# A change to a kernel

A Trainium2 kernel in Tile. Each change is traced through the code before it is run; then its result is given, and at the end why.

## The inputs

The reference program's inputs, by name, type and shape:

~~~text
L0_attn_X: float32 [2, 2048, 512]
L0_attn_ln_g: float32 [512]
L0_attn_ln_b: float32 [512]
L0_attn_Wq: float32 [512, 512]
L0_attn_bq: float32 [512]
L0_attn_Wk: float32 [512, 512]
L0_attn_bk: float32 [512]
L0_attn_Wv: float32 [512, 512]
L0_attn_bv: float32 [512]
L0_attn_Wo: float32 [512, 512]
L0_attn_bo: float32 [512]
L0_ffn_gate_up_packed: int32 [2816, 64]
L0_ffn_gate_up_scales: float16 [4, 2816]
L0_ffn_down_packed: int32 [512, 176]
L0_ffn_down_scales: float16 [11, 512]
~~~

## The kernel

This version passes the check below. Parts that the changes do not touch are left out, as marked.

~~~python
import math
from contextlib import ExitStack
from itertools import accumulate
import concourse.bass as bass
import concourse.tile as tile
from concourse import mybir
from concourse.masks import make_identity
from concourse._compat import with_exitstack
F32 = mybir.dt.float32
F32R = mybir.dt.float32r
F16 = mybir.dt.float16
BF16 = mybir.dt.bfloat16
FP8 = mybir.dt.float8e4
I32 = mybir.dt.int32
AF = mybir.ActivationFunctionType
ALU = mybir.AluOpType
AX = mybir.AxisListType
PSUM = bass.MemoryType.PSUM
DRAM = bass.MemoryType.DRAM
P = 128
D = 512
TB = 512
NB, S = 2, 2048
NT = NB * S
NBLK = NT // TB
NH, DH = 16, 32
NHG = 4
I = 1408
NIT = I // P
NOT = 2 * NIT
NG = D // P
LN_EPS = 1e-5
RMS_EPS = 1e-6
NEG = -1e30
NJ = S // TB
FIRST_A = 5
@with_exitstack
def macaron(ctx, tc, x, ln_g, ln_b, Wq, bq, Wk, bk, Wv, bv, Wo, bo,
# ... lines 39 to 41 left out
    outf = out.rearrange("b s d -> (b s) d")
    const = ctx.enter_context(tc.tile_pool(name="const", bufs=1))
    dram = ctx.enter_context(tc.tile_pool(name="dram", bufs=1, space=DRAM))
    sb = ctx.enter_context(tc.tile_pool(name="sb", bufs=1))
    x1_d = dram.tile([NT, D], F32, name="x1_d")
    wd_d = dram.tile([(NIT + 1) // 2, P, 4, D], F32, name="wd_d")
    q_d = dram.tile([NB, NH, 96, S], F32, name="q_d")
    k_d = dram.tile([NB, NH, 98, S], F32, name="k_d")
    v_d = dram.tile([NT, D], F32, name="v_d")
    rec_d = dram.tile([NB * NHG * NJ, 4, TB], F32, name="rec_d")
    av_d = dram.tile([2, D, NT], F32, name="av_d")
    SLOTS = dict(kt=6, u=10, ea=2, eh=3, ex=2)
    def quad(tag, name, dt=F32R):
        return sb.tile([P, 4, TB], dt, name=name, tag=tag, bufs=SLOTS[tag])
    def duo(tag, name, dt=F32):
        return sb.tile([P, 2, TB], dt, name=name, tag=tag, bufs=SLOTS[tag])
    def small(shape, name, dt=F32, bufs=4):
        return sb.tile(shape, dt, name=name, tag=name, bufs=bufs)
    def scratch(name):
        return sb.tile([P, 2, P], F32, name=name, tag="scratch", bufs=1)
    def row(src):
        t = sb.tile([P, D], F32, name="row", tag="row", bufs=1)
        nc.sync.dma_start(out=t, in_=src.rearrange("(o d) -> o d", o=1).broadcast_to([P, D]))
        return t
    ident = const.tile([P, P], F32, name="ident")
    make_identity(nc, ident)
    ident_b = const.tile([P, P], BF16, name="ident_b")
    make_identity(nc, ident_b)
    ones32 = const.tile([P, DH], F32, name="ones32")
    nc.vector.memset(ones32, 1.0)
    mhalf = const.tile([P, 1], F32, name="mhalf")
    nc.vector.memset(mhalf, -0.5)
    mask_qk = const.tile([P, TB], BF16, name="mask_qk")
# ... lines 75 to 77 left out
    mask_kq = const.tile([P, P], BF16, name="mask_kq")
    nc.vector.memset(mask_kq, 0.0)
    nc.gpsimd.affine_select(out=mask_kq, in_=mask_kq, pattern=[[1, P]], base=0,
                            channel_multiplier=-1, compare_op=ALU.is_ge, fill=NEG)
    v_gu = const.tile([P, NG, 2 * I], F32R, name="v_gu")
    s_gu = const.tile([P, NOT, NG], F32, name="s_gu")
    s_dn = const.tile([P, 4, NIT], F32, name="s_dn")
    prev = {}
    nosync = mybir.DependencyInfo(mybir.DependencyClass.NoSync, mybir.DependencyReason.DATA)
    def pin(eng, bi):
        if eng in prev:
            tc.add_manual_dep(bi.ins, prev[eng].name, nosync, reason="order")
        prev[eng] = bi.ins
    def mm(ps, lhsT, rhs, start, stop):
        pin('pe', nc.tensor.matmul(out=ps, lhsT=lhsT, rhs=rhs, start=start, stop=stop))
    def tr(ps, src, idn):
        pin('pe', nc.tensor.transpose(ps, src, idn))
    def load(out, in_):
        bi = nc.sync.dma_start(out=out, in_=in_)
        if 'pe' in prev:
            tc.add_manual_dep(bi.ins, prev['pe'].name, nosync, reason="slot")
    def run_all(gen):
        for _ in gen:
            pass
    def unpack(w4, t1, t2, by):
        shl, shr, band, bor = (ALU.logical_shift_left, ALU.logical_shift_right,
                               ALU.bitwise_and, ALU.bitwise_or)
        _, t, g, _ = w4.shape
# ... lines 106 to 117 left out
    def dequant(pp, wd, ready, after_first):
        W = sb.tile([P, 2048], I32, name="W", tag="u", bufs=SLOTS["u"])
        Wd = sb.tile([P, 2048], I32, name="Wd", tag="u", bufs=SLOTS["u"])
        tmp = sb.tile([P, 2048], I32, name="tmp", tag="u", bufs=SLOTS["u"])
        hf = sb.tile([P, 4096], F16, name="hf", tag="u", bufs=SLOTS["u"])
        sc = sb.tile([P, 4096], F16, name="sc", tag="u", bufs=SLOTS["u"])[:NG, :2 * I]
        scp = sb.tile([P, 4096], F16, name="scp", tag="u", bufs=SLOTS["u"])[:NG, :2 * I]
# ... lines 125 to 131 left out
        def load_w(a, b):
            for part in range(2):
                for h in range(2):
                    o = part * NIT
                    nc.sync.dma_start(out=w[64 * h:64 * h + 64, o + a:o + b],
                                      in_=src[h][:, o + a:o + b])
# ... lines 138 to 147 left out
        pss = pp.tile([P, 1024], F16, name="pss", tag="mm")
# ... lines 149 to 151 left out
        for c, its in enumerate(chunks):
# ... lines 153 to 158 left out
            if c == 0:
                yield
                psd = pp.tile([P, 1024], F16, name="psd", tag="mm")
# ... lines 162 to 170 left out
            for k, it in enumerate(its):
                for part in range(2):
                    pt = pp.tile([P, 4, P], F32, name="pt", tag="mm")
# ... lines 174 to 178 left out
                pt = pp.tile([P, 4, P], F32, name="pt", tag="mm")
# ... lines 180 to 193 left out
    def ln_scale(xs, double):
        st = small([P, 6], "st")
        nc.vector.bn_stats(st, xs)
        mv = small([P, 2], "mv")
        nc.vector.bn_aggr(mv, st)
        var = mv[:, 1:2]
        ve = small([P, 1], "ve")
        nc.vector.tensor_scalar(ve, var, LN_EPS, None, ALU.add)
        r1 = small([P, 1], "r1")
        nc.gpsimd.tensor_tensor(r1, ve, mhalf, ALU.pow)
        if not double:
            return mv, r1
        v2 = small([P, 1], "v2")
        nc.vector.tensor_tensor(v2, r1, r1, ALU.mult)
        nc.vector.tensor_scalar(v2, v2, var, LN_EPS, ALU.mult, ALU.add)
        r2 = small([P, 1], "r2")
        nc.gpsimd.tensor_tensor(r2, v2, mhalf, ALU.pow)
        nc.vector.tensor_tensor(r2, r2, r1, ALU.mult)
        return mv, r2
    def prep(ps, xs, res, tag="u", affine=None, before=None, last=False):
        hi, lo = quad(tag, "xhi"), quad(tag, "xlo")
        res += [hi, lo]
        xns = []
        def norm(s):
            x_ = xs(s)
            mv, r = ln_scale(x_, affine is not None)
            if affine is not None:
                xn = dst = srcv = x_
            else:
                if s % 2 == 0:
                    xns.append(duo("ex", "xn"))
                xn = xns[s // 2][:, s % 2, :]
                dst = xn.rearrange("p (g h b) -> p g h b", g=NG, h=2)
                srcv = x_.rearrange("p (g b h) -> p g h b", g=NG, h=2)
            nc.vector.tensor_scalar(dst, srcv, mv[:, 0:1], r, ALU.subtract, ALU.mult)
            return xn
        def trans(s, xn):
            c = slice(s * P, (s + 1) * P)
            pt = ps()
            pt = pt.rearrange("p (g t) -> p g t", t=P)
            for g in range(NG):
                tr(pt[:, g, :], xn[:, g * P:(g + 1) * P], ident)
                if g < NG - 1:
                    yield
            src = pt
            if affine is not None:
                gT, bT = affine
                src = xn.rearrange("p (g t) -> p g t", t=P)
                for g in range(NG):
                    nc.vector.tensor_scalar(src[:, g, :], pt[:, g, :], gT[:, g:g + 1],
                                            bT[:, g:g + 1], ALU.mult, ALU.add)
            nc.scalar.activation(hi[:, :, c], src, AF.Copy)
            eng = nc.vector if affine is None else nc.gpsimd
            eng.tensor_tensor(lo[:, :, c], src, hi[:, :, c].bitcast(F32), ALU.subtract)
            yield
        ready = []
        for s in range(4):
            if before is not None:
                yield from before(s)
            ready.append((s, norm(s)))
            yield
            if not last and s >= 2:
                yield from trans(*ready.pop(0))
        for r in ready:
            yield from trans(*r)
    def filler(gen, total, slots, start=0):
        state = [gen, -start, 0]
        def step(all_=False):
            state[1] += 1
            while state[0] is not None and (all_ or state[2] * (slots - start) < total * state[1]):
                state[2] += 1
                try:
                    next(state[0])
                except StopIteration:
                    state[0] = None
        return step
    def blk(t, b, s):
        return t[b * TB + s * P:b * TB + (s + 1) * P, :]
    def load_x(src, b):
        xt = quad("u", "xt", F32)
        for s in range(4):
            load(xt[:, s, :], blk(src, b, s))
        return xt
    LAG = 2
    AFTER = 12
    X_AT = 32
    X7_AT = 24
    QS = 8
    QS0 = 4
    EW = nc.gpsimd
    EV = nc.vector
    WSLOT = 84, 60
    X0_AT = 28
    DN_SPLIT = (2, 1, 2, 1, 2, 1, 2, 1)
    def ffn_stream(pp, pd, wd, blocks, first, dst, fill, weights=None, after=None):
        pend = []
        def down(b, it, hp, xt, dn):
            wh, wl = (wd[it // 2][:, 2 * (it % 2) + i, :] for i in range(2))
            for s in range(4):
                c = slice(s * P, (s + 1) * P)
                if it == 0:
                    dn.append(pd.tile([P, D], F32, name=f"dn{s}", tag=f"dn{s}"))
                mm(dn[s], hp[:, 0, c], wh, it == 0, False)
                yield
                mm(dn[s], hp[:, 0, c], wl, False, False)
                yield
                mm(dn[s], hp[:, 1, c], wh, False, it == NIT - 1)
                if it == NIT - 1:
                    ss = small([P, 1], "ss")
                    sq = scratch("sq").rearrange("p a b -> p (a b)").bitcast(BF16)
                    nc.scalar.activation(sq, dn[s], AF.Square, accum_out=ss)
                    nc.vector.tensor_scalar(ss, ss, 4.0 / D, 4.0 * RMS_EPS, ALU.mult, ALU.add)
                    rr = small([P, 1], "rr")
                    nc.gpsimd.tensor_tensor(rr, ss, mhalf, ALU.pow)
                    nc.vector.scalar_tensor_tensor(xt[:, s, :], in0=dn[s], scalar=rr,
                                                   in1=xt[:, s, :], op0=ALU.mult, op1=ALU.add)
                    nc.sync.dma_start(out=blk(dst, b, s), in_=xt[:, s, :])
                yield
        def advance(n):
            for _ in range(n):
                if next(pend[0], 1) == 1:
                    pend.pop(0)
                    return
        cur = first
        for b in blocks:
            xt, hi, lo = cur
            step, nxt = fill(b)
            dn = []
            for it in range(NIT):
                a = duo("ea", "a")
                drain = len(pend) >= LAG
                for part in range(2):
                    ot = it + part * NIT
                    acc = a[:, part, :]
                    for g in range(NG):
                        if weights and b == blocks[0]:
                            weights(it, 4 * part + g)
                        pg = pp.tile([P, TB], F32, name="pg", tag="mm")
                        w = v_gu[:, g, ot * P:(ot + 1) * P]
                        mm(pg, w, hi[:, g, :], True, False)
                        mm(pg, w, lo[:, g, :], False, True)
                        sg = s_gu[:, ot, g:g + 1]
                        if g == 0:
                            nc.scalar.activation(acc, pg, AF.Copy, scale=sg)
                        else:
                            nc.vector.scalar_tensor_tensor(acc, in0=pg, scalar=sg, in1=acc,
                                                           op0=ALU.mult, op1=ALU.add)
                        if drain:
                            advance(DN_SPLIT[4 * part + g])
                        step()
                    if part == 0:
                        nc.scalar.activation(acc, acc, AF.Silu)
                if drain:
                    assert next(pend[0], 1) == 1
                    pend.pop(0)
                h = a[:, 1, :]
                nc.gpsimd.tensor_tensor(h, a[:, 0, :], h, ALU.mult)
                hp = duo("eh", "hp", F32R)
                nc.scalar.activation(hp[:, 0, :], h, AF.Copy)
                nc.gpsimd.tensor_tensor(hp[:, 1, :], h, hp[:, 0, :].bitcast(F32), ALU.subtract)
                pend.append(down(b, it, hp, xt, dn))
            step(True)
            cur = nxt
        for g in pend:
            run_all(g)
            if after:
                for _ in range(AFTER):
                    next(after(cur))
        return cur
    gT, bT, bqT, bkT = (const.tile([P, NG], F32, name=n) for n in ("gT", "bT", "bqT", "bkT"))
    wd = [quad("kt", f"wd{i}") for i in range((NIT + 1) // 2)]
    ws = []
    def load_weight(W, eng, res, tag="u", raw_tag="u"):
        raw = quad(raw_tag, "raw", F32)
        load(raw, W.rearrange("(g p) d -> p g d", p=P))
        yield
        hi, lo = quad(tag, "whi"), quad(tag, "wlo")
        res.append((hi, lo))
        for g in range(NG):
            nc.scalar.activation(hi[:, g], raw[:, g], AF.Copy)
            eng.tensor_tensor(lo[:, g], raw[:, g], hi[:, g].bitcast(F32), ALU.subtract)
            yield
    def normed_x1(b):
        x_ = []
        for s in range(4):
            if s % 2 == 0:
                x_.append(duo("ex", "x1"))
            load(x_[-1][:, s % 2, :], blk(x1_d, b, s))
        return lambda s: x_[s // 2][:, s % 2, :]
    def qkv(b, hi, lo, new):
        bb, t0 = b // NJ, (b % NJ) * TB
        def three(ps, L, R):
            k = 0
            for x_, y_ in ((0, 0), (0, 1), (1, 0)):
                for g in range(NG):
                    mm(ps, L[x_](g), R[y_](g), k == 0, k == 3 * NG - 1)
                    k += 1
                    yield
        for w, bias in enumerate((bqT, bkT)):
            for f in range(4):
                ps = new()
                yield from three(ps, [lambda g, W=W: W[:, g, f * P:(f + 1) * P] for W in ws[w]],
                                 [lambda g, X=X: X[:, g, :] for X in (hi, lo)])
                q2 = duo("eh", "q2", F32R)
                qh, ql = q2[:, 0, :], q2[:, 1, :]
                nc.scalar.activation(qh, ps, AF.Identity, bias=bias[:, f:f + 1])
                nc.vector.scalar_tensor_tensor(ql, in0=ps, scalar=bias[:, f:f + 1],
                                               in1=qh.bitcast(F32), op0=ALU.add,
                                               op1=ALU.subtract)
                dst = (q_d, k_d)[w][bb, 4 * f:4 * f + 4, :, t0:t0 + TB]
                for src, r in ((qh, 0), (ql, 1), (qh, 2)) if w == 0 else \
                        ((qh, 0), (qh, 1), (ql, 2)):
                    nc.sync.dma_start(out=dst[:, 32 * r:32 * r + 32, :], in_=src.bitcast(F32))
        for s in range(4):
            ps = new()
            yield from three(ps, [lambda g, X=X: X[:, g, s * P:(s + 1) * P] for X in (hi, lo)],
                             [lambda g, W=W: W[:, g, :] for W in ws[2]])
            if s % 2 == 0:
                vt = duo("ea", "vt")
            nc.vector.tensor_tensor(vt[:, s % 2, :], ps, bvb, ALU.add)
            nc.sync.dma_start(out=blk(v_d, b, s), in_=vt[:, s % 2, :])
    blk0, x1_1, wv = [], [], []
    with tc.tile_pool(name="pp1", bufs=4, space=PSUM) as pp, \
            tc.tile_pool(name="pd1", bufs=1, space=PSUM) as pd:
        def ps1():
            return pp.tile([P, TB], F32, name="ps", tag="mm")
        def normed_x(b, nxt):
            if not nxt:
                nxt.append(load_x(xf, b))
            yield
            yield from prep(ps1, lambda s: nxt[0][:, s, :], nxt)
        def first_x1(x_, nxt):
            yield
            yield from prep(ps1, x_, nxt, affine=(gT, bT))
            x1_1.append(normed_x1(1))
            wv.append(load_weight(Wv, EV, ws, "u", "kt"))
            next(wv[0])
            yield
        def both(*fs):
            def step(all_=False):
                for f in fs:
                    f(all_)
            return step
        def fill1(b):
            nxt = []
            if b == 4:
                ones = duo("ea", "ones")
                nc.gpsimd.memset(ones, 1.0)
                for c in range(4):
                    nc.sync.dma_start(
                        out=k_d[:, :, 96:98, c * TB:(c + 1) * TB].rearrange("b h r t -> (b h) r t"),
                        in_=ones[:NB * NH])
            if 0 < b < NBLK - 1:
                nxt.append(load_x(xf, b + 1))
            step = filler(normed_x(b + 1, nxt), 21, 84, X_AT if b else X0_AT) \
                if b < NBLK - 1 else filler(first_x1(normed_x1(0), nxt), 22, 84, X7_AT)
            if b < NBLK - 2:
                return step, nxt
            w = filler(load_weight(Wq if b == NBLK - 2 else Wk, EW, ws), 5, *WSLOT)
            return both(w, step), nxt
        first = []
        ready = [0]
        dq = dequant(pp, wd, ready, lambda: first.append(load_x(xf, 0)))
        next(dq)
        for t, src in ((gT, ln_g), (bT, ln_b), (bqT, bq), (bkT, bk)):
            nc.sync.dma_start(out=t, in_=src.rearrange("(g p) -> p g", p=P))
        bvb = row(bv)
        run_all(prep(ps1, lambda s: first[0][:, s, :], first))
        def weights(it, slot):
            while ready[0] <= it:
                next(dq)
            if slot % 2 and ready[0] < min(it + 3, NIT):
                next(dq)
        def after1(halves):
            if not blk0:
                blk0.append(qkv(0, *halves, ps1))
                run_all(wv[0])
            return blk0[0]
        first = ffn_stream(pp, pd, wd, range(NBLK), first, x1_d, fill1, weights, after1)
        run_all(dq)
    scale = 1.0 / math.sqrt(DH)
    steps = [(b, hg, j) for b in range(NB) for hg in range(NHG) for j in range(NJ)]
    EARLY = 2
    ktiles, vtiles, qtiles = {}, {}, {}
    def load_qk(i):
        b, hg, j = steps[i]
        for tiles, src, tag in ((ktiles, k_d, "kt"), (qtiles, q_d, "kt" if i < EARLY else "u")):
            n = src.shape[2]
            t = quad(tag, "k" if src is k_d else "q")[:98]
            load(t[:n].bitcast(F32), src[b, 4 * hg:4 * hg + 4, :, j * TB:(j + 1) * TB]
                 .rearrange("h r t -> r h t"))
            tiles[steps[i]] = t
    def load_v(b, hg, i):
        t = sb.tile([P, 8, P], F32, name="v", tag="eh", bufs=SLOTS["eh"])
        load(t, v_d[b * S + i * 8 * P:b * S + (i + 1) * 8 * P, hg * P:(hg + 1) * P]
             .rearrange("(k p) d -> p k d", p=P))
        vtiles[b, hg, i] = t
    at = dict(pe=0.0, dve=0.0, act=0.0, pool=0.0)
    free = dict(pa=[0.0] * 3, st=[0.0] * 3)
    mode = [0]
    def spend(eng, cost, ready=0.0):
        at[eng] = max(at[eng], ready) + cost
        return at[eng]
    def pe_spend(cost, ready=0.0, tiled=False):
        if mode[0] and not tiled:
            cost += 87
        mode[0] = tiled
        return spend('pe', cost, ready)
    def ring(name, t):
        free[name] = free[name][1:] + [t]
    SUMS = {4: "0ppp", 8: "0ppdpppp", 12: "0ppdppddpppp", 16: "0ppdppddppdppppe"}
    LASTSUM = "0ddpddpddpddpddp"
    PRO_AT = 14
    DEN_LAG = 3
    MARGIN = 0.13
    AHEAD = 2
    RAMP = 0.2
    SLACK = 0.03
    def a_cost(w):
        return 65 + w * 1.04
    def st_cost(k, n):
        return 4 * max(min(TB, P * (n - k)), 256) / 2.4
    def pv_cost(k, n):
        return 87 + min(TB, P * (n - k)) / 0.6 * (1 + (SUMS[n][k] == 'd' and k > 0 and SUMS[n][k - 1] != 'd'))
    def share(costs):
        t = list(accumulate(costs, initial=0))
        return [x / t[-1] for x in t], t[-1]
    fa, ta = share(sum(4 * a_cost(P * (qs + 1)) + 4 * j * a_cost(TB) for qs in range(4))
                   for j in range(NJ))
    fb, tb = share(sum(st_cost(k, n) + pv_cost(k, n) for k in range(n))
                   for n in range(4, 4 * NJ + 4, 4))
    lead = max(fa[j + 1] - fb[j] for j in range(NJ)) + MARGIN
    def target(x):
        if x >= fb[NJ - 1]:
            return x + lead
        j = max(j for j in range(NJ - 1) if fb[j] <= x)
        y = [fa[j + 1] + RAMP, fa[j + 2] + RAMP]
        return min(y[0] + (y[1] - y[0]) * (x - fb[j]) / (fb[j + 1] - fb[j]), x + lead)
    psums = ctx.enter_context(ExitStack())
    psA = psums.enter_context(tc.tile_pool(name="psA", bufs=3, space=PSUM))
    def pass_a():
        todo = []
        cost = 0
        for i, (b, hg, j) in enumerate(steps):
            if EARLY < i + 1 < len(steps):
                load_qk(i + 1)
            qt = qtiles[b, hg, j]
            mx = small([P, 16, NJ], "mx", bufs=2)
            for h in range(4):
                for qs in range(4):
                    lq = qt[0:96, h, qs * P:(qs + 1) * P]
                    for c in range(j + 1):
                        w = TB if c < j else (qs + 1) * P
                        m = max(w, 256)
                        yield cost, free['pa'][0]
                        cost = a_cost(w)
                        pa = psA.tile([P, TB], F32, name="pa", tag="pa")
                        mm(pa[:, :m], lq, ktiles[b, hg, c][0:96, h, :m], True, True)
                        t = pe_spend(m / 2.4 + 3, free['pa'][0])
                        ring('pa', spend('dve', cost, t + 200) + 60)
                        mo = mx[:, 4 * h + qs, c:c + 1]
                        if c < j:
                            pin('dve', nc.vector.tensor_reduce(mo, pa, AX.X, ALU.max))
                        else:
                            pin('dve', nc.vector.tensor_tensor_reduce(
                                out=pa[:, :w], in0=pa[:, :w], in1=mask_qk[:, TB - w:],
                                scale=1.0, scalar=2 * NEG, op0=ALU.add, op1=ALU.max,
                                accum_out=mo))
                        if todo and next(todo[0], 1) == 1:
                            todo.pop(0)
            todo.append(put_max(qt, mx, j + 1))
        for g in todo:
            run_all(g)
    def put_max(qt, mx, nch):
        yield
        m = mx[:, :, 0]
        if nch > 1:
            m = small([P, 16], "m", bufs=2)
            pin('dve', nc.vector.tensor_reduce(m, mx[:, :, :nch], AX.X, ALU.max))
        for _ in range(4):
            yield
        pm = psA.tile([P, TB], F32, name="pm", tag="pa")
        tr(pm[0:16, 0:P], m, ident)
        ring('pa', pe_spend(110, free['pa'][0]) + 420)
        t = scratch("mm")[0:16].bitcast(F32R)
        ml, mh = t[:, 0, :], t[:, 1, :]
        mf = ml.bitcast(F32)
        pin('act', nc.scalar.activation(mf, pm[0:16, 0:P], AF.Copy, scale=-1.0))
        pin('act', nc.scalar.activation(mh, mf, AF.Copy))
        spend('act', 320, at['pe'] + 200)
        yield
        yield
        pin('dve', nc.vector.tensor_tensor(ml, mf, mh.bitcast(F32), ALU.subtract))
        spend('dve', 150)
        for r, t in ((96, mh), (97, ml)):
            nc.sync.dma_start(out=qt[r:r + 1].bitcast(F32)
                              .rearrange("o h (s q) -> o (h s) q", q=P),
                              in_=t.bitcast(F32))
    with tc.tile_pool(name="pp2", bufs=5, space=PSUM) as pp:
        def ps2():
            return pp.tile([P, TB], F32, name="ps", tag="mm")
        ga, ra = pass_a(), None
        cur = first
        slot = [0]
        pa_ = 0.0
        EARLY_N = sum(16 * (j + 1) for j in range(EARLY))
        na = 0
        def ahead(b):
            nonlocal ra, pa_, na
            if b >= FIRST_A:
                slot[0] += 1
                if na < EARLY_N and na * (NBLK - FIRST_A) * 144 < slot[0] * (EARLY_N + 1):
                    ra = next(ga)
                    pa_ += ra[0]
                    na += 1
        LOADS = (FIRST_A - 1, 40), (FIRST_A, 40), (NBLK - 1, 20)
        for b in range(NBLK):
            nxt = []
            step = lambda all_=False: None
            if b + 1 < NBLK:
                x_ = normed_x1(b + 1) if b else x1_1[0]
                step = filler(prep(ps2, x_, nxt, affine=(gT, bT)), 20, 134 if b else 144 - 4 * AFTER, QS if b else QS0)
            n = 0
            for _ in qkv(b, *cur, ps2) if b else blk0[0]:
                step()
                ahead(b)
                n += 1
                if (b, n) in LOADS:
                    load_qk(LOADS.index((b, n)))
            step(True)
            cur = nxt
    psB = psums.enter_context(tc.tile_pool(name="psB", bufs=3, space=PSUM))
    psC = psums.enter_context(tc.tile_pool(name="psC", bufs=1, space=PSUM))
    for e in at:
        at[e] = 0.0
    for r in free:
        free[r] = [0.0] * 3
    def den_mm(den, src, c, start, stop):
        for h in range(4):
            mm(den[h * 32:(h + 1) * 32, c:], ones32, src[:, h, c:], start, stop)
        pe_spend((TB - c) / 0.6 + 60, 0, True)
    def who(s, k):
        return LASTSUM[k] if s == steps[-1] else SUMS[4 * s[2] + 4][k]
    pos = [0]
    def pass_b():
        units = [(s, k) for s in steps for k in range(4 * (s[2] + 1))]
        state, done = {}, {}
        def scores(s, k, h):
            b, hg, j = s
            r = k - 4 * j
            q0 = P * max(r, 0)
            c0 = min(q0, TB - 256)
            m = 1 if c0 < 256 else 2
            if h % m:
                return
            kt, qt = ktiles[b, hg, k // 4], qtiles[s]
            if h == 0:
                state[s, k] = quad("u", "p", F32), q0
            p = state[s, k][0]
            st = psB.tile([P, TB], F32, name="st", tag="st")
            st = st[:, c0:].rearrange("p (o q) -> p o q", o=1) if m == 1 else \
                st.rearrange("p (o q) -> p o q", o=2)
            for i in range(m):
                mm(st[:, i, :], kt[:, h + i, (k % 4) * P:(k % 4 + 1) * P], qt[:, h + i, c0:],
                   i == 0, r < 0)
                t = pe_spend((TB - c0) / 2.4 + 3, free['st'][0])
            if r >= 0:
                mask = mask_kq.rearrange("p (o q) -> p o q", o=1).broadcast_to([P, m, P])
                mm(st[:, :, q0 - c0:q0 - c0 + P], ident_b, mask, False, True)
                t = pe_spend(107)
            t = spend('act', m * (TB - q0) * 0.833 + 52, t + 200)
            ring('st', t + 60)
            done[s, k] = t
            pin('act', nc.scalar.activation(p[:, h:h + m, q0:], st[:, :, q0 - c0:], AF.Exp,
                                            scale=scale))
        def finish(s, out, den, acc):
# ... lines 670 to 672 left out
            if new:
                den = psC.tile([P, TB], F32, name="den", tag="den")
# ... lines 675 to 705 left out
        for i, (s, k) in enumerate(units):
            pos[0] = i
            b, hg, j = s
            n = 4 * (j + 1)
            cost = pv_cost(k, n)
            nxt = units[i + AHEAD] if i + AHEAD < len(units) else None
            if nxt:
                cost += st_cost(nxt[1], 4 * nxt[0][2] + 4)
            for h in range(2):
                yield cost / 4, free['st'][0]
                if nxt:
                    scores(*nxt, h)
            if i == 0 or (j == NJ - 1 and k == 8 and i + 8 < len(units)):
                nb, nhg, _ = units[min(i, 1) * (i + 8)][0]
                load_v(nb, nhg, 0)
                load_v(nb, nhg, 1)
            if k == 0:
                av = psC.tile([P, TB], F32, name="av", tag="av")
                den, acc = None, None
            p, q0 = state.pop((s, k))
            ready = done.pop((s, k)) + 60
            yield 0, ready
            v = vtiles[b, hg, k // 8]
            for h in range(4):
                mm(av[h * 32:(h + 1) * 32, q0:], v[:, k % 8, h * 32:(h + 1) * 32],
                   p[:, h, q0:], k == 0, k == n - 1)
            pe_spend((TB - q0) / 0.6 + 60, ready, True)
            if k == 1 and late:
                next(late[-1])
# ... lines 735 to 742 left out
            elif how != "p":
                if group is None:
                    group = p, q0
                else:
                    g = group[0]
                    spend('dve', 60 + 4.17 * (TB - q0), at['pe'])
                    pin('dve', nc.vector.tensor_tensor(g[:, :, q0:], g[:, :, q0:], p[:, :, q0:],
                                                       ALU.add))
                if how == "e" or after != "d":
                    new = den is None
                    if new:
                        den = psC.tile([P, TB], F32, name="den", tag="den")
                    direct.append((i + (1 if group[0] is p or s == steps[-1] else DEN_LAG), den, *group, new, False))
                    group = None
            if k == n - 1:
                out_av = duo(("ea", "ex")[j % 2], "out_av", F32R)
                pin('act', nc.scalar.activation(out_av[:, 0, :].bitcast(F32), av, AF.Copy))
                spend('act', 478, at['pe'] + 200)
            for h in range(2, 4):
                yield cost / 4, free['st'][0]
                if nxt:
                    scores(*nxt, h)
            if how == "p":
                spend('pool', 105 + 8.5 * (TB - q0), at['pe'])
                pin('pool', nc.gpsimd.tensor_tensor(acc[:, :, q0:], acc[:, :, q0:],
                                                    p[:, :, q0:], ALU.add))
            if k == n - 1:
                late.append(finish(s, out_av, den, acc))
        while direct:
            den_mm(*direct.pop(0)[1:])
        for g in late:
            run_all(g)
    def load4(b):
        xt = quad("u", "xt", F32)
        for s in range(4):
            load(xt[:, s, :], blk(x1_d, b, s))
        at_ = [quad("u", "at") for _ in range(2)]
        for i in range(2):
            load(at_[i].bitcast(F32), av_d[i, :, b * TB:(b + 1) * TB]
                 .rearrange("(g p) t -> p g t", p=P))
        return xt, at_
    def prep4(b, ps_, eng, last=False):
        xt, at_ = load4(b)
        def oproj(s):
            eng.tensor_tensor(xt[:, s, :], xt[:, s, :], bob, ALU.add)
            ps = ps_()
            k = 0
            for a, w in ((0, 0), (0, 1), (1, 0)):
                for g in range(NG):
                    mm(ps, at_[a][:, g, s * P:(s + 1) * P], wo[w][:, g, :], k == 0, k == 11)
                    k += 1
                    if k < 12:
                        yield
            nc.vector.tensor_tensor(xt[:, s, :], xt[:, s, :], ps, ALU.add)
            yield
        nxt = [xt]
        return prep(ps_, lambda s: xt[:, s, :], nxt, tag="u", before=oproj, last=last), nxt
    def load_wd(i, tag):
        wd[i] = quad(tag, f"wd{i}")
        n = min(4, 2 * (NIT - 2 * i))
        load(wd[i][:, :n].bitcast(F32), wd_d[i, :, :n])
    gb = pass_b()
    ra, rb = next(ga), next(gb)
    pb_ = 0.0
    pro, done = None, 0
    while ra or rb:
        if not ra and pro is None:
            bob = row(bo)
            wo = []
            run_all(load_weight(Wo, nc.vector, wo, "kt", "u"))
            wo = wo[0]
            pro, first = prep4(0, lambda: psA.tile([P, TB], F32, name="ps", tag="pa"),
                               nc.vector, True)
            wd = [None] * ((NIT + 1) // 2)
            for i in range(1, 5):
                load_wd(i, "kt")
        if not (ra and rb):
            go_a = bool(ra)
        else:
            gap = pa_ / ta - target(pb_ / tb)
            ea, eb = max(ra[1], at['pe']), max(rb[1], at['pe'])
            if gap < -SLACK or gap > SLACK or abs(ea - eb) < 1:
                go_a = gap < 0
            else:
                go_a = ea < eb
        if go_a:
            ra = next(ga, None)
            pa_ += ra[0] if ra else 0
        else:
            rb = next(gb, None)
            pb_ += rb[0] if rb else 0
            if pro is not None and done < 51 and pos[0] >= len(steps) * (2 * NJ + 2) - PRO_AT:
                next(pro)
                done += 1
    for i in (0, 5):
        load_wd(i, "u")
    run_all(pro)
    psums.close()
    with tc.tile_pool(name="pp4", bufs=4, space=PSUM) as pp, \
            tc.tile_pool(name="pd4", bufs=1, space=PSUM) as pd:
        def fill4(b):
            if b + 1 < NBLK:
                g, nxt = prep4(b + 1, lambda: pp.tile([P, TB], F32, name="ps", tag="mm"),
                               nc.gpsimd)
                return filler(g, 68, 84, 24), nxt
            return (lambda all_=False: None), None
        ffn_stream(pp, pd, wd, range(NBLK), first, outf, fill4)
_INS = ['L0_attn_X', 'L0_attn_ln_g', 'L0_attn_ln_b', 'L0_attn_Wq', 'L0_attn_bq', 'L0_attn_Wk',
        'L0_attn_bk', 'L0_attn_Wv', 'L0_attn_bv', 'L0_attn_Wo', 'L0_attn_bo',
        'L0_ffn_gate_up_packed', 'L0_ffn_gate_up_scales', 'L0_ffn_down_packed',
        'L0_ffn_down_scales']
_OUTS = [((2, 2048, 512), 'float32')]
def kernel(**inputs):
# ... lines 856 to 859 left out
    from concourse.bass_utils import run_bass_kernel_spmd as _run
    nc = _bacc.Bacc("TRN2", target_bir_lowering=False, num_devices=1)
    arrays, args = {}, []
    for name in _INS:
        a = _np.ascontiguousarray(inputs[name])
        arrays[f"in_{name}_dram"] = a
        args.append(nc.dram_tensor(f"in_{name}_dram", a.shape, _mybir.dt.from_np(a.dtype), kind="ExternalInput").ap())
    for i, (shape, dtype) in enumerate(_OUTS):
        dt = _mybir.dt.from_np(_np.dtype(dtype))
        args.append(nc.dram_tensor(f"out_{i}_dram", shape, dt, kind="ExternalOutput").ap())
# ... lines 870 to 875 left out
~~~

## The check

Each version is built for the chip and then run in the instruction-level simulator with its race detector on. The run must end, and the outputs must be finite and agree with the reference within bounds. A version can fail by a data race, a semaphore race, a deadlock, NaN or inf, wrong values, a read of memory that it has not written, or a refusal by the build. The simulator fills memory that was never written with NaN and refuses most reads of bytes that still belong to an earlier tile. Tile gives a tile its slot at its first write; tiles of one tag take their slots in the order in which the code first writes them, while other ready work may be reordered; a deadlock over slots is found when the kernel is built.

## Change 1, to the kernel above

~~~diff
--- before.py
+++ after.py
@@ -211,9 +211,7 @@
         nc.vector.tensor_tensor(r2, r2, r1, ALU.mult)
         return mv, r2
     def prep(ps, xs, res, tag="u", affine=None, before=None, last=False):
-        hi, lo = quad(tag, "xhi"), quad(tag, "xlo")
-        res += [hi, lo]
-        xns = []
+        xns, halves = [], []
         def norm(s):
             x_ = xs(s)
             mv, r = ln_scale(x_, affine is not None)
@@ -228,6 +226,10 @@
             nc.vector.tensor_scalar(dst, srcv, mv[:, 0:1], r, ALU.subtract, ALU.mult)
             return xn
         def trans(s, xn):
+            if s == 0:
+                halves.extend(quad(tag, name) for name in ("xhi", "xlo"))
+                res.extend(halves)
+            hi, lo = halves
             c = slice(s * P, (s + 1) * P)
             pt = ps()
             pt = pt.rearrange("p (g t) -> p g t", t=P)
@@ -285,14 +287,14 @@
     WSLOT = 84, 60
     X0_AT = 28
     DN_SPLIT = (2, 1, 2, 1, 2, 1, 2, 1)
-    def ffn_stream(pp, pd, wd, blocks, first, dst, fill, weights=None, after=None):
+    def ffn_stream(new, wd, blocks, first, dst, fill, weights=None):
         pend = []
         def down(b, it, hp, xt, dn):
             wh, wl = (wd[it // 2][:, 2 * (it % 2) + i, :] for i in range(2))
             for s in range(4):
                 c = slice(s * P, (s + 1) * P)
                 if it == 0:
-                    dn.append(pd.tile([P, D], F32, name=f"dn{s}", tag=f"dn{s}"))
+                    dn.append(new(f"dn{s}"))
                 mm(dn[s], hp[:, 0, c], wh, it == 0, False)
                 yield
                 mm(dn[s], hp[:, 0, c], wl, False, False)
@@ -328,7 +330,7 @@
                     for g in range(NG):
                         if weights and b == blocks[0]:
                             weights(it, 4 * part + g)
-                        pg = pp.tile([P, TB], F32, name="pg", tag="mm")
+                        pg = new("mm")
                         w = v_gu[:, g, ot * P:(ot + 1) * P]
                         mm(pg, w, hi[:, g, :], True, False)
                         mm(pg, w, lo[:, g, :], False, True)
@@ -341,6 +343,7 @@
                         if drain:
                             advance(DN_SPLIT[4 * part + g])
                         step()
+                        yield False
                     if part == 0:
                         nc.scalar.activation(acc, acc, AF.Silu)
                 if drain:
@@ -356,10 +359,7 @@
             cur = nxt
         for g in pend:
             run_all(g)
-            if after:
-                for _ in range(AFTER):
-                    next(after(cur))
-        return cur
+            yield True
     gT, bT, bqT, bkT = (const.tile([P, NG], F32, name=n) for n in ("gT", "bT", "bqT", "bkT"))
     wd = [quad("kt", f"wd{i}") for i in range((NIT + 1) // 2)]
     ws = []
@@ -412,7 +412,7 @@
                 vt = duo("ea", "vt")
             nc.vector.tensor_tensor(vt[:, s % 2, :], ps, bvb, ALU.add)
             nc.sync.dma_start(out=blk(v_d, b, s), in_=vt[:, s % 2, :])
-    blk0, x1_1, wv = [], [], []
+    x1_1, wv, cur = [], [], []
     with tc.tile_pool(name="pp1", bufs=4, space=PSUM) as pp, \
             tc.tile_pool(name="pd1", bufs=1, space=PSUM) as pd:
         def ps1():
@@ -436,17 +436,17 @@
             return step
         def fill1(b):
             nxt = []
-            if b == 4:
-                ones = duo("ea", "ones")
+            if b == 1:
+                ones = quad("u", "ones", F32)[:NB * NH, :2]
                 nc.gpsimd.memset(ones, 1.0)
                 for c in range(4):
                     nc.sync.dma_start(
                         out=k_d[:, :, 96:98, c * TB:(c + 1) * TB].rearrange("b h r t -> (b h) r t"),
-                        in_=ones[:NB * NH])
+                        in_=ones)
             if 0 < b < NBLK - 1:
                 nxt.append(load_x(xf, b + 1))
             step = filler(normed_x(b + 1, nxt), 21, 84, X_AT if b else X0_AT) \
-                if b < NBLK - 1 else filler(first_x1(normed_x1(0), nxt), 22, 84, X7_AT)
+                if b < NBLK - 1 else filler(first_x1(normed_x1(0), cur), 22, 84, X7_AT)
             if b < NBLK - 2:
                 return step, nxt
             w = filler(load_weight(Wq if b == NBLK - 2 else Wk, EW, ws), 5, *WSLOT)
@@ -464,13 +464,16 @@
                 next(dq)
             if slot % 2 and ready[0] < min(it + 3, NIT):
                 next(dq)
-        def after1(halves):
-            if not blk0:
-                blk0.append(qkv(0, *halves, ps1))
-                run_all(wv[0])
-            return blk0[0]
-        first = ffn_stream(pp, pd, wd, range(NBLK), first, x1_d, fill1, weights, after1)
-        run_all(dq)
+        def new1(tag):
+            return (pp if tag == "mm" else pd).tile([P, TB], F32, name="pg" if tag == "mm" else tag, tag=tag)
+        blk0 = None
+        for tail in ffn_stream(new1, wd, range(NBLK), first, x1_d, fill1, weights):
+            if tail:
+                if blk0 is None:
+                    run_all(wv[0])
+                    blk0 = qkv(0, *cur, ps1)
+                for _ in range(AFTER):
+                    next(blk0)
     scale = 1.0 / math.sqrt(DH)
     steps = [(b, hg, j) for b in range(NB) for hg in range(NHG) for j in range(NJ)]
     EARLY = 2
@@ -491,6 +494,7 @@
     at = dict(pe=0.0, dve=0.0, act=0.0, pool=0.0)
     free = dict(pa=[0.0] * 3, st=[0.0] * 3)
     mode = [0]
+    pos_a = [0]
     def spend(eng, cost, ready=0.0):
         at[eng] = max(at[eng], ready) + cost
         return at[eng]
@@ -503,7 +507,8 @@
         free[name] = free[name][1:] + [t]
     SUMS = {4: "0ppp", 8: "0ppdpppp", 12: "0ppdppddpppp", 16: "0ppdppddppdppppe"}
     LASTSUM = "0ddpddpddpddpddp"
-    PRO_AT = 14
+    PRO_AT = 16
+    P4_WAIT = 20
     DEN_LAG = 3
     MARGIN = 0.13
     AHEAD = 2
@@ -535,6 +540,7 @@
         todo = []
         cost = 0
         for i, (b, hg, j) in enumerate(steps):
+            pos_a[0] = i
             if EARLY < i + 1 < len(steps):
                 load_qk(i + 1)
             qt = qtiles[b, hg, j]
@@ -563,7 +569,8 @@
                             todo.pop(0)
             todo.append(put_max(qt, mx, j + 1))
         for g in todo:
-            run_all(g)
+            for _ in g:
+                yield 0, at['dve']
     def put_max(qt, mx, nch):
         yield
         m = mx[:, :, 0]
@@ -593,7 +600,6 @@
         def ps2():
             return pp.tile([P, TB], F32, name="ps", tag="mm")
         ga, ra = pass_a(), None
-        cur = first
         slot = [0]
         pa_ = 0.0
         EARLY_N = sum(16 * (j + 1) for j in range(EARLY))
@@ -614,7 +620,7 @@
                 x_ = normed_x1(b + 1) if b else x1_1[0]
                 step = filler(prep(ps2, x_, nxt, affine=(gT, bT)), 20, 134 if b else 144 - 4 * AFTER, QS if b else QS0)
             n = 0
-            for _ in qkv(b, *cur, ps2) if b else blk0[0]:
+            for _ in qkv(b, *cur, ps2) if b else blk0:
                 step()
                 ahead(b)
                 n += 1
@@ -755,7 +761,7 @@
                     direct.append((i + (1 if group[0] is p or s == steps[-1] else DEN_LAG), den, *group, new, False))
                     group = None
             if k == n - 1:
-                out_av = duo(("ea", "ex")[j % 2], "out_av", F32R)
+                out_av = duo("eh" if s == steps[-1] else ("ea", "ex")[j % 2], "out_av", F32R)
                 pin('act', nc.scalar.activation(out_av[:, 0, :].bitcast(F32), av, AF.Copy))
                 spend('act', 478, at['pe'] + 200)
             for h in range(2, 4):
@@ -801,18 +807,38 @@
         wd[i] = quad(tag, f"wd{i}")
         n = min(4, 2 * (NIT - 2 * i))
         load(wd[i][:, :n].bitcast(F32), wd_d[i, :, :n])
+    pools = []
+    def new4(tag):
+        if not pools:
+            return psA.tile([P, TB], F32, name="pg", tag="pa")
+        return pools[tag != "mm"].tile([P, TB], F32, name="pg" if tag == "mm" else tag, tag=tag)
+    def fill4(b):
+        if b + 1 < NBLK:
+            g, nxt = prep4(b + 1, lambda: new4("mm"), nc.gpsimd)
+            return filler(g, 68, 84, 24), nxt
+        return (lambda all_=False: None), None
     gb = pass_b()
     ra, rb = next(ga), next(gb)
     pb_ = 0.0
-    pro, done = None, 0
+    pro, done, early, stream = None, 0, 0, None
+    PRO_N = 1.3
+    EARLY4 = 16
+    wait, wo = P4_WAIT, None
     while ra or rb:
-        if not ra and pro is None:
+        if pos_a[0] == len(steps) - 1 and not wo:
             bob = row(bo)
-            wo = []
-            run_all(load_weight(Wo, nc.vector, wo, "kt", "u"))
-            wo = wo[0]
-            pro, first = prep4(0, lambda: psA.tile([P, TB], F32, name="ps", tag="pa"),
-                               nc.vector, True)
+            wo = [quad("kt", "wo") for _ in range(2)]
+            for c in range(2):
+                raw = duo("eh", "raw")
+                load(raw, Wo[c * D // 2:(c + 1) * D // 2].rearrange("(g p) d -> p g d", p=P))
+                for g in range(2):
+                    hi, lo = (w[:, 2 * c + g] for w in wo)
+                    nc.scalar.activation(hi, raw[:, g], AF.Copy)
+                    nc.vector.tensor_tensor(lo, raw[:, g], hi.bitcast(F32), ALU.subtract)
+        if not ra and wait:
+            wait -= 1
+        elif not ra and pro is None and not stream:
+            pro, first = prep4(0, lambda: new4("mm"), nc.vector, True)
             wd = [None] * ((NIT + 1) // 2)
             for i in range(1, 5):
                 load_wd(i, "kt")
@@ -831,22 +857,28 @@
         else:
             rb = next(gb, None)
             pb_ += rb[0] if rb else 0
-            if pro is not None and done < 51 and pos[0] >= len(steps) * (2 * NJ + 2) - PRO_AT:
-                next(pro)
-                done += 1
+            if pro and pos[0] >= len(steps) * (2 * NJ + 2) - PRO_AT:
+                done += PRO_N
+                while pro and done >= 1:
+                    if next(pro, 1) == 1:
+                        pro, stream = None, ffn_stream(new4, wd, range(NBLK), first, outf, fill4)
+                    done -= 1
+            elif stream and early < EARLY4:
+                next(stream)
+                early += 1
+    if pro:
+        run_all(pro)
+        stream = ffn_stream(new4, wd, range(NBLK), first, outf, fill4)
     for i in (0, 5):
         load_wd(i, "u")
-    run_all(pro)
+    while early < EARLY4:
+        next(stream)
+        early += 1
     psums.close()
     with tc.tile_pool(name="pp4", bufs=4, space=PSUM) as pp, \
             tc.tile_pool(name="pd4", bufs=1, space=PSUM) as pd:
-        def fill4(b):
-            if b + 1 < NBLK:
-                g, nxt = prep4(b + 1, lambda: pp.tile([P, TB], F32, name="ps", tag="mm"),
-                               nc.gpsimd)
-                return filler(g, 68, 84, 24), nxt
-            return (lambda all_=False: None), None
-        ffn_stream(pp, pd, wd, range(NBLK), first, outf, fill4)
+        pools += [pp, pd]
+        run_all(stream)
 _INS = ['L0_attn_X', 'L0_attn_ln_g', 'L0_attn_ln_b', 'L0_attn_Wq', 'L0_attn_bq', 'L0_attn_Wk',
         'L0_attn_bk', 'L0_attn_Wv', 'L0_attn_bv', 'L0_attn_Wo', 'L0_attn_bo',
         'L0_ffn_gate_up_packed', 'L0_ffn_gate_up_scales', 'L0_ffn_down_packed',
~~~

### Trace

1. The hunks, in order.
- `prep`: `hi, lo` (tag "u") are created in `trans(0)` and appended to `res` there.
- `ffn_stream`: becomes a generator. PSUM comes from `new(tag)`; it yields False per `pg` group and True per drained tail.
- `blk0, x1_1, wv` becomes `x1_1, wv, cur`.
- `fill1`: `ones` moves from "ea" at b=4 to a "u" quad at b=1; `first_x1` fills `cur`.
- Phase 1 driver: a loop over the generator; `run_all(dq)` is gone.
- `pos_a`, `PRO_AT=16` and `P4_WAIT=20` are new.
- `pass_a`: the trailing `put_max` now yields.
- The last `out_av` goes to "eh".
- `wo` is loaded early, into two "kt" quads through two "eh" raws.
- `new4` and `fill4` are hoisted; `pro` runs at 1.3 per B step; up to 16 stream steps run inside pass B.

2. `prep`. Does any reader unpack `res` before `trans(0)`? `xt, hi, lo = cur` runs after `step(True)`, after phase 1's `run_all(prep(...))`, or after `pro` is exhausted; `qkv(b, *cur, ...)` also follows `step(True)`. The first write of `hi` was already in `trans(0)`, so slot order is unchanged. Closed.

3. `ones`. It has shape [32, 2, 512], and each DMA destination is [32, 2, 512]. The memset writes exactly `[:32, :2]`, which is what is read. At b=1 the six dequant tiles are finished with, so tag "u" has room.

4. `run_all(dq)` removed. `weights` at it=10 runs `while ready[0] <= it`, so `ready` reaches 11=NIT. Whether anything follows the last yield lies in left-out lines; no finding rests on it.

5. `cur` and `blk0`. `first_x1(..., cur)` puts exactly [hi, lo] in `cur` by `step(True)` at b=7. The first tail runs `run_all(wv[0])`, then `qkv(0, *cur, ps1)`. Two generators remain in `pend`, so 24 trips of `blk0` are taken, as before.

6. `pass_a` tail. Could the scores of step 31 be issued before rows 96 and 97 of its q tile are written? Costs: A's steps are 6365, 15925, 25484, 35044, so `fa` = 0, .077, .269, .577, 1. B's are about 4827, 12853, 20880, 28907, sum 67467, so `fb` = 0, .072, .262, .572, 1. `lead` = .4285+.13 = .558. A is forced on whenever it falls .03 behind, so its last yields are taken by x of about 7.46. Step 31's first scores come two units before x=7.57, that is about 7.53. The rows are written first in program order.

7. `wo`. A enters step 31 at 7.577, with B near x=7.02, just past step 27. k31 is already loaded, so the two `wo` tiles take the slots of k26 and k27, whose last scores are issued. In "eh", hg 7's v tiles were loaded at step 27, k=8; raw0 takes hg 6's second v slot, and raw1 may follow raw0. The activations carry no `pin`, so they can float. All values of both tiles are written (c=0,1 times g=0,1). Closed.

8. When does `pro` start and end? A ends in about unit 6 of step 30; 20 more trips bring B to about unit 10 or 11, before unit 304 (32·10−16). From the first yield of unit 304, each B step adds 1.3. `pro` has 4·12 (oproj) + 4 + 16 = 68 yields, so call 69 ends it. Trips: 53 give 68 calls, trip 54 makes call 69. The printed unit has five yields, so trip 54 is yield 4 of k=10. The first `next(stream)` is on trip 55, yield 5 of k=10.

9. Its data: block 0 and block 1 of `x1_d` and `av_d` belong to batch 0, stored long before. The early 16 trips are its 0 and 1, so no `dn` tile is asked for before `pools` is filled. PSUM comes from `psA`, three banks, idle since A ended. No fault there.

10. The "u" slots at trip 55. The first `next(stream)` runs `step, nxt = fill(b)`, then `prep4(1)`, then `load4`: `xt1` and two `at1` quads, all "u", written by DMA. p12 already has its slot (its h=0 score came in yield 1 of k=10). Next in "u" order after these three is p13. What is held among the 10 slots?
- q31, until the scores of k=15 (`"kt" if i < EARLY else "u"`).
- xt0, hi0, lo0, for the whole of block 0.
- The accumulator of step 31, which the pool adds write up to k=15. Its creation is left out, but as `acc[:, :, q0:]` takes p tiles whole it is taken to be p0.
- p10, p11, p12.

That is eight. The at0 pair is free, since oproj is over. So xt1 and the first at1 take slots nine and ten; the second at1 waits.

11. Who frees a slot? `LASTSUM` has d at 10 and 11, p at 12. The add of p11 into p10 follows pv11; then p11 is free and the second at1 takes it, being earlier in order. p13 then needs one more.
- p10 waits for its `den_mm`, queued for `i + 1`, unit 12.
- p12 waits for pv12, also unit 12.
- xt1 and at1 wait for the block 1 filler, whose start is 24, past the 16 early trips.
- q31, xt0, hi0, lo0 and the accumulator are held to later points still.

12. Can PE reach unit 12 without p13? `mm` pins PE order: score13 h0, h1, pv11, score13 h2, h3, then score14, pv12, den. For k=13, r=1, c0=128, so m=1 and each head takes its own `st` bank. `psB` has three: h0, h1, h2 fill them. h3 needs exp13 h0 to be done; that exp writes p13, which has no slot. So PE stands before pv12 and the den matmul, the only releases possible. The cycle is p13 → p10/p12 → PE → st bank → exp13 → p13.

13. Could a later start avoid it? p13 would have to be first written before `load4(1)`, which needs the stream two trips later. The printed yields give trip 55; only an unseen yield or an accumulator outside "u" would change the count. In the old code block 1 was loaded after pass B was over, so these three tiles never competed with p tiles.

14. Weighing. Steps 2 to 9 show no misread. The count in steps 10 to 12 comes to eleven tiles wanted for ten slots, with every release behind the blocked PE queue. The forecast is a deadlock over "u" slots, found at build; the uncertainty is the left-out accumulator lines and the margin of one slot.

Verdict before the run: it deadlocks (chance of passing: 30 in 100).

### Result

The version deadlocked.

~~~text
DeadlockException: Deadlock detected!
Tile wd4_19190 (needed by I-19191, InstDMACopy from kernel.py::96) is waiting for a slot of tag 'kt' of pool 'sb' (bufs=6); all of that tag's slots are held by k_18073, wd1_19184, wd2_19186, wd3_19188, wo_18479, wo_18480.
Tile p_19609 (needed by I-19613, InstActivation from kernel.py::673) is waiting for a slot of tag 'u' of pool 'sb' (bufs=10); all of that tag's slots are held by at_19592, at_19593, p_19171, p_19500, p_19563, q_18075, xhi_19496, xlo_19497, xt_19175, xt_19587.
Tile st_19644 (needed by I-19645, InstMatmult from kernel.py::92) is waiting for a slot of tag 'st' (without tag= or offset=, a tile's tag is its name) of pool 'psB' (bufs=3); all of that tag's slots are held by st_19610, st_19618, st_19636.
If the tiles on a line above must be live at the same time, raise bufs= for their tag or give some of them another tag.
  line 902, in kernel: with _tile.TileContext(nc, schedule_with_timeline_sim=True) as tc:
~~~

## Trying a fix

Steps 10 to 12 found this: `xt_19587`, `at_19592` and `at_19593` are block 1's loads, so `p_19609` gets none of ten "u" slots and three `st` tiles stay full. Those loads must come after pass B; their first reader already does.

~~~diff
--- before.py
+++ after.py
@@ -779,12 +779,18 @@
         for g in late:
             run_all(g)
+    hold4 = []
     def load4(b):
         xt = quad("u", "xt", F32)
-        for s in range(4):
-            load(xt[:, s, :], blk(x1_d, b, s))
         at_ = [quad("u", "at") for _ in range(2)]
-        for i in range(2):
-            load(at_[i].bitcast(F32), av_d[i, :, b * TB:(b + 1) * TB]
-                 .rearrange("(g p) t -> p g t", p=P))
+        def fetch():
+            for s in range(4):
+                load(xt[:, s, :], blk(x1_d, b, s))
+            for i in range(2):
+                load(at_[i].bitcast(F32), av_d[i, :, b * TB:(b + 1) * TB]
+                     .rearrange("(g p) t -> p g t", p=P))
+        if b == 1:
+            hold4.append(fetch)
+        else:
+            fetch()
         return xt, at_
     def prep4(b, ps_, eng, last=False):
@@ -875,4 +881,5 @@
         next(stream)
         early += 1
+    hold4.pop()()
     psums.close()
     with tc.tile_pool(name="pp4", bufs=4, space=PSUM) as pp, \
~~~

Pass B keeps five long-lived "u" tiles, leaving five for p tiles. Afterwards `wd0`, `wd5`, block 0's three, block 1's three loads and its two halves make ten, as before the change. The filler first reads block 1 at step 25, past the 16 early trips. The 'kt' wait ends with step 31's scores. Left-out `finish` lines could still clash with the early `a` and `hp` tiles in "ea" and "eh". Chance of passing: 77 in 100.

The patched version passed the check.

The run shows that the deadlock is gone and that the two hunks pass together; the patched version was not run on a chip. The patch cures the fault for the check. "Those loads must come after pass B" is too strong: by the slot rule and the printed lines a place inside it should do once the last p tiles have slots. Block 1's loads are no longer queued inside pass B, while the 16 early stream steps keep their place. "five long-lived" counts an accumulator whose creation is in left-out lines.

## Why change 1 failed

A "u" tile waits until one of the tag's ten slots is released, by the stated slot rule and the message. A phase started early may therefore leave a tile waiting only where some release that the tile can use does not depend on work held up by that tile. Before the change `ffn_stream` of phase 4 ran after `psums.close()`, so block 1's tiles could not compete with p tiles.

On a chip. The build stops while the instructions are being ordered, so no program exists and nothing reaches a chip.

The trace in hindsight. Steps 10 to 12 decided it, and the count of trip 55, the eight held tiles and the 68 yields all stand. Slightly off, without effect on the finding, are step 6's costs: the formulas give 15924 for A's second step, not "15925", and 4828, 12856, 20884, 28912 and 67480 where the step has "about 4827, 12853, 20880, 28907, sum 67467"; the shares round as stated. False, also without effect, is step 9's "idle since A ended": `pro` takes its PSUM tiles from `psA` through `new4("mm")` until it ends on trip 54.

Step 13 says that p13's earlier first write "needs the stream two trips later". The patched version shows otherwise: the loads can be separated from the stream, whose start is left where it was. The deadlock's ten holders include p_19171, which fits p0 as the accumulator in "u" and so settles step 13's doubt. That guess, and the yield count of a pass B unit, rested on partly left-out lines.

To carry over. When a later phase's generator is started inside an earlier one, count the tiles that its early steps first write in each shared tag, in the order of those writes, and check whether every release that a waiting tile needs lies behind work that the waiting tile itself holds up.
